# Layer-0 edge loop: the x1·sh1 products move to GpSimd through a four-slot buffer with its own semaphore, and the stitch phase's head gathers get a separate turn-taker

A Trainium2 kernel in raw Bass, reviewed for correctness before it was run.

## The reference

~~~python
import numpy as np
import jax
import jax.numpy as jnp
def _softmax(x, axis=-1):
    return jax.nn.softmax(x, axis=axis)
def _gelu(x):
    return jax.nn.gelu(x, approximate=True)
def _silu(x):
    return jax.nn.silu(x)
def _sigmoid(x):
    return jax.nn.sigmoid(x)
def _layernorm(x, axis=-1, eps=1e-05):
    m = jnp.mean(x, axis=axis, keepdims=True)
    v = jnp.var(x, axis=axis, keepdims=True)
    return (x - m) / jnp.sqrt(v + eps)
def _scatter_add(tgt, idx, src, axis=0):
    return tgt.at[idx].add(src)
def _segment_sum(src, seg, n):
    return jax.ops.segment_sum(src, seg, n)
kernel_name = 'mk_gnn_preln_d2_gnn_r8_1206c7'
def setup_inputs(seed: int=0):
    np.random.seed(seed)
    _w = jnp.asarray
    def _rec_inputs():
        import jax
        import jax.numpy as jnp
        _gk = jax.random.key(seed)
        x = -0.0003713 + 1 * jax.random.normal(jax.random.fold_in(_gk, 1), (12500, 256), jnp.float32)
        src = jax.random.randint(jax.random.fold_in(_gk, 2), (200000,), 0, 12500, jnp.int32)
        dst = jax.random.randint(jax.random.fold_in(_gk, 3), (200000,), 0, 12500, jnp.int32)
        _o = jnp.argsort(dst, stable=True)
        src = src[_o]
        dst = dst[_o]
        edge_attr_16 = -0.000153872 + 1.00011 * jax.random.normal(jax.random.fold_in(_gk, 12), (200000, 16), jnp.float32)
        edge_attr_4 = 0.0007022 + 0.999661 * jax.random.normal(jax.random.fold_in(_gk, 13), (200000, 4), jnp.float32)
        return (x, src, dst, edge_attr_16, edge_attr_4)
    x, src, dst, edge_attr_16, edge_attr_4 = _rec_inputs()
    def _L0_gnn_setup():
        import jax, jax.numpy as jnp
        import numpy as np
        N, E, C, R, HID = (6250, 62500, 64, 16, 64)
        key = jax.random.key(seed)
        ks = jax.random.split(key, 24)
        g = lambda k, shape, s=1.0: jax.random.normal(k, shape, dtype=jnp.float32) * s
        cs = C ** (-0.5)
        inp = {'h': g(ks[0], (N, 4 * C)), 'edge_index': jax.random.randint(ks[1], (2, E), 0, N), 'edge_sh': g(ks[2], (E, 4)), 'edge_rbf': g(ks[3], (E, R)), 'W_up0': g(ks[4], (C, C), cs), 'W_up1': g(ks[5], (C, C), cs), 'M1': g(ks[6], (R, HID), R ** (-0.5)), 'M2': g(ks[7], (HID, HID), HID ** (-0.5)), 'M3': g(ks[8], (HID, HID), HID ** (-0.5)), 'M4': g(ks[9], (HID, 4 * C), HID ** (-0.5)), 'W_lin0': g(ks[10], (C, C), cs), 'W_lin1': g(ks[11], (C, C), cs), 'Wsc0': g(ks[12], (C, C), cs), 'Wsc1': g(ks[13], (C, C), cs), 'Wc0': g(ks[14], (C, 5)), 'Wc1': g(ks[15], (C, 4)), 'WB0': g(ks[16], (C, C), cs), 'WB1': g(ks[17], (C, C), cs), 'gamma0': jnp.ones((C,), jnp.float32), 'beta0': jnp.zeros((C,), jnp.float32), 'gamma1': jnp.ones((C,), jnp.float32)}
        return inp
    _L0_gnn_all = _L0_gnn_setup()
    _L0_gnn_in = {k: v for k, v in _L0_gnn_all.items() if k in ('W_up0', 'W_up1', 'M1', 'M2', 'M3', 'M4', 'W_lin0', 'W_lin1', 'Wsc0', 'Wsc1', 'Wc0', 'Wc1', 'WB0', 'WB1', 'gamma0', 'beta0', 'gamma1')}
    del _L0_gnn_all
    def _L1_gnn_setup():
        import jax, jax.numpy as jnp
        import numpy as np
        N_NODES = 6250
        N_EDGES = 100000
        IN_FEATS = 256
        OUT_FEATS = 64
        HEADS = 4
        NEG_SLOPE = 0.2
        W_SCALE = 0.05
        def gat_layer(h, src, dst, W, al, ar, b):
            H, F = al.shape
            n = h.shape[0]
            feat = (h @ W).reshape(n, H, F)
            el = jnp.sum(feat * al[None], axis=-1)
            er = jnp.sum(feat * ar[None], axis=-1)
            e = jax.nn.leaky_relu(el[src] + er[dst], NEG_SLOPE)
            m = jax.ops.segment_max(e, dst, num_segments=n)
            ex = jnp.exp(e - m[dst])
            denom = jax.ops.segment_sum(ex, dst, num_segments=n)
            a = ex / denom[dst]
            msg = feat[src] * a[:, :, None]
            out = jax.ops.segment_sum(msg, dst, num_segments=n)
            out = out + b.reshape(1, H, F)
            out = jax.nn.elu(out)
            return out.reshape(n, H * F)
        key = jax.random.key(seed)
        ks = jax.random.split(key, 12)
        h = jax.random.normal(ks[0], (N_NODES, IN_FEATS), dtype=jnp.float32)
        src = jax.random.randint(ks[1], (N_EDGES,), 0, N_NODES, dtype=jnp.int32)
        dst = jax.random.randint(ks[2], (N_EDGES,), 0, N_NODES, dtype=jnp.int32)
        W1 = jax.random.normal(ks[3], (IN_FEATS, HEADS * OUT_FEATS), dtype=jnp.float32) * W_SCALE
        al1 = jax.random.normal(ks[4], (HEADS, OUT_FEATS), dtype=jnp.float32) * W_SCALE
        ar1 = jax.random.normal(ks[5], (HEADS, OUT_FEATS), dtype=jnp.float32) * W_SCALE
        b1 = jnp.zeros((HEADS * OUT_FEATS,), dtype=jnp.float32)
        W2 = jax.random.normal(ks[6], (HEADS * OUT_FEATS, HEADS * OUT_FEATS), dtype=jnp.float32) * W_SCALE
        al2 = jax.random.normal(ks[7], (HEADS, OUT_FEATS), dtype=jnp.float32) * W_SCALE
        ar2 = jax.random.normal(ks[8], (HEADS, OUT_FEATS), dtype=jnp.float32) * W_SCALE
        b2 = jnp.zeros((HEADS * OUT_FEATS,), dtype=jnp.float32)
        return {'h': h, 'src': src, 'dst': dst, 'W1': W1, 'al1': al1, 'ar1': ar1, 'b1': b1, 'W2': W2, 'al2': al2, 'ar2': ar2, 'b2': b2}
    _L1_gnn_all = _L1_gnn_setup()
    _L1_gnn_in = {k: v for k, v in _L1_gnn_all.items() if k in ('W1', 'al1', 'ar1', 'b1', 'W2', 'al2', 'ar2', 'b2')}
    del _L1_gnn_all
    return {'x': x, 'src': src, 'dst': dst, 'edge_attr_16': edge_attr_16, 'edge_attr_4': edge_attr_4, 'L0_gnn_W_up0': _L0_gnn_in['W_up0'], 'L0_gnn_W_up1': _L0_gnn_in['W_up1'], 'L0_gnn_M1': _L0_gnn_in['M1'], 'L0_gnn_M2': _L0_gnn_in['M2'], 'L0_gnn_M3': _L0_gnn_in['M3'], 'L0_gnn_M4': _L0_gnn_in['M4'], 'L0_gnn_W_lin0': _L0_gnn_in['W_lin0'], 'L0_gnn_W_lin1': _L0_gnn_in['W_lin1'], 'L0_gnn_Wsc0': _L0_gnn_in['Wsc0'], 'L0_gnn_Wsc1': _L0_gnn_in['Wsc1'], 'L0_gnn_Wc0': _L0_gnn_in['Wc0'], 'L0_gnn_Wc1': _L0_gnn_in['Wc1'], 'L0_gnn_WB0': _L0_gnn_in['WB0'], 'L0_gnn_WB1': _L0_gnn_in['WB1'], 'L0_gnn_gamma0': _L0_gnn_in['gamma0'], 'L0_gnn_beta0': _L0_gnn_in['beta0'], 'L0_gnn_gamma1': _L0_gnn_in['gamma1'], 'L1_gnn_W1': _L1_gnn_in['W1'], 'L1_gnn_al1': _L1_gnn_in['al1'], 'L1_gnn_ar1': _L1_gnn_in['ar1'], 'L1_gnn_b1': _L1_gnn_in['b1'], 'L1_gnn_W2': _L1_gnn_in['W2'], 'L1_gnn_al2': _L1_gnn_in['al2'], 'L1_gnn_ar2': _L1_gnn_in['ar2'], 'L1_gnn_b2': _L1_gnn_in['b2']}
def reference(x, src, dst, edge_attr_16, edge_attr_4, L0_gnn_W_up0, L0_gnn_W_up1, L0_gnn_M1, L0_gnn_M2, L0_gnn_M3, L0_gnn_M4, L0_gnn_W_lin0, L0_gnn_W_lin1, L0_gnn_Wsc0, L0_gnn_Wsc1, L0_gnn_Wc0, L0_gnn_Wc1, L0_gnn_WB0, L0_gnn_WB1, L0_gnn_gamma0, L0_gnn_beta0, L0_gnn_gamma1, L1_gnn_W1, L1_gnn_al1, L1_gnn_ar1, L1_gnn_b1, L1_gnn_W2, L1_gnn_al2, L1_gnn_ar2, L1_gnn_b2):
    import jax
    import jax.numpy as jnp
    def _L0_gnn_ref(h, edge_index, edge_sh, edge_rbf, W_up0, W_up1, M1, M2, M3, M4, W_lin0, W_lin1, Wsc0, Wsc1, Wc0, Wc1, WB0, WB1, gamma0, beta0, gamma1):
        import jax, jax.numpy as jnp
        import numpy as np
        N, E, C, R, HID = (6250, 62500, 64, 16, 64)
        n = h.shape[0]
        h0 = h[:, :C]
        h1 = h[:, C:].reshape(n, C, 3)
        up0 = h0 @ W_up0
        up1 = jnp.einsum('ncx,cd->ndx', h1, W_up1)
        r = jax.nn.silu(edge_rbf @ M1)
        r = jax.nn.silu(r @ M2)
        r = jax.nn.silu(r @ M3)
        tpw = (r @ M4).reshape(-1, 4, C)
        snd, rcv = (edge_index[0], edge_index[1])
        x0 = up0[snd]
        x1 = up1[snd]
        sh0 = edge_sh[:, 0]
        sh1 = edge_sh[:, 1:]
        inv3 = 1.0 / jnp.sqrt(jnp.float32(3.0))
        m0e = tpw[:, 0] * x0 * sh0[:, None] + tpw[:, 3] * jnp.einsum('ecx,ex->ec', x1, sh1) * inv3
        m1e = tpw[:, 1][:, :, None] * x0[:, :, None] * sh1[:, None, :] + tpw[:, 2][:, :, None] * x1 * sh0[:, None, None]
        msg0 = jax.ops.segment_sum(m0e, rcv, num_segments=n)
        msg1 = jax.ops.segment_sum(m1e, rcv, num_segments=n)
        A0 = msg0 @ W_lin0
        A1 = jnp.einsum('ncx,cd->ndx', msg1, W_lin1)
        sc0 = h0 @ Wsc0
        sc1 = jnp.einsum('ncx,cd->ndx', h1, Wsc1)
        vv = jnp.sum(A1 * A1, -1)
        B0 = Wc0[:, 0] * A0 + Wc0[:, 1] * A0 * A0 + Wc0[:, 2] * vv + Wc0[:, 3] * A0 ** 3 + Wc0[:, 4] * A0 * vv
        B1 = (Wc1[:, 0] + Wc1[:, 1] * A0 + Wc1[:, 2] * A0 * A0 + Wc1[:, 3] * vv)[..., None] * A1
        o0 = B0 @ WB0 + sc0
        o1 = jnp.einsum('ncx,cd->ndx', B1, WB1) + sc1
        eps = jnp.float32(1e-05)
        mu = jnp.mean(o0, 0)
        xc = o0 - mu
        var = jnp.mean(xc * xc, 0)
        n0 = xc * jax.lax.rsqrt(var + eps) * gamma0 + beta0
        nrm1 = jnp.mean(jnp.sum(o1 * o1, -1) / 3.0, 0)
        n1 = o1 * (jax.lax.rsqrt(nrm1 + eps) * gamma1)[None, :, None]
        return jnp.concatenate([n0, n1.reshape(n, 3 * C)], -1)
    def _L1_gnn_ref(h, src, dst, W1, al1, ar1, b1, W2, al2, ar2, b2):
        import jax, jax.numpy as jnp
        import numpy as np
        N_NODES = 6250
        N_EDGES = 100000
        IN_FEATS = 256
        OUT_FEATS = 64
        HEADS = 4
        NEG_SLOPE = 0.2
        W_SCALE = 0.05
        def gat_layer(h, src, dst, W, al, ar, b):
            H, F = al.shape
            n = h.shape[0]
            feat = (h @ W).reshape(n, H, F)
            el = jnp.sum(feat * al[None], axis=-1)
            er = jnp.sum(feat * ar[None], axis=-1)
            e = jax.nn.leaky_relu(el[src] + er[dst], NEG_SLOPE)
            m = jax.ops.segment_max(e, dst, num_segments=n)
            ex = jnp.exp(e - m[dst])
            denom = jax.ops.segment_sum(ex, dst, num_segments=n)
            a = ex / denom[dst]
            msg = feat[src] * a[:, :, None]
            out = jax.ops.segment_sum(msg, dst, num_segments=n)
            out = out + b.reshape(1, H, F)
            out = jax.nn.elu(out)
            return out.reshape(n, H * F)
        h = gat_layer(h, src, dst, W1, al1, ar1, b1)
        h = gat_layer(h, src, dst, W2, al2, ar2, b2)
        return h
    edge_index = jnp.stack([src, dst])
    h = jnp.maximum(_layernorm(x, axis=-1), 0.0)
    x = x + _L0_gnn_ref(h, edge_index, edge_attr_4, edge_attr_16, L0_gnn_W_up0, L0_gnn_W_up1, L0_gnn_M1, L0_gnn_M2, L0_gnn_M3, L0_gnn_M4, L0_gnn_W_lin0, L0_gnn_W_lin1, L0_gnn_Wsc0, L0_gnn_Wsc1, L0_gnn_Wc0, L0_gnn_Wc1, L0_gnn_WB0, L0_gnn_WB1, L0_gnn_gamma0, L0_gnn_beta0, L0_gnn_gamma1)
    h = jnp.maximum(_layernorm(x, axis=-1), 0.0)
    x = x + _L1_gnn_ref(h, src, dst, L1_gnn_W1, L1_gnn_al1, L1_gnn_ar1, L1_gnn_b1, L1_gnn_W2, L1_gnn_al2, L1_gnn_ar2, L1_gnn_b2)
    return x
_drawn_inputs = setup_inputs
def setup_inputs(seed=0):
    import zlib
    import numpy as np
    out = dict(_drawn_inputs(seed))
    spreads = {'L0_gnn_gamma0': (1.0, 0.2),
     'L0_gnn_beta0': (0.0, 0.1),
     'L0_gnn_gamma1': (1.0, 0.2),
     'L1_gnn_b1': (0.0, 0.1),
     'L1_gnn_b2': (0.0, 0.1)}
    factors = {'L1_gnn_al1': 8.0, 'L1_gnn_ar1': 60.555, 'L1_gnn_al2': 64.0, 'L1_gnn_ar2': 196.394}
    for name, (base, spread) in spreads.items():
        noise = np.random.default_rng([zlib.crc32(name.encode()), seed]).standard_normal(out[name].shape)
        drawn = base * np.exp(spread * noise) if base else spread * noise
        out[name] = jnp.asarray(drawn.astype(out[name].dtype))
    for name, factor in factors.items():
        out[name] = (out[name] * factor).astype(out[name].dtype)
    return out
~~~

## The kernel before

This version passed the check below.

Parts that the change does not touch are left out, as marked.

~~~python
from contextlib import ExitStack, contextmanager
import numpy as np
import concourse.bass as bass
from concourse import mybir
F32, I32, BF16 = mybir.dt.float32, mybir.dt.int32, mybir.dt.bfloat16
ALU, ACT = mybir.AluOpType, mybir.ActivationFunctionType
P = 128
N, E, C, H, HID, R = 12500, 200000, 64, 4, 64, 16
D = 4 * C
NT = 104
NP_ = NT * P
NB = 2
NG = NT // NB
K = 4
W = NB * P
HALF = 4 * P
FULL = N // W
LAST = N - FULL * W
SBT = 32
SB = -(-E // (SBT * P))
T = SB * SBT
EP = T * P
TG = 14
TP = T // TG
CH = EP // P
GR = D + 2 * H
SPARE = 4
BIG = 1.0e30
SKIP = float(1 << 22)
EPS = 1e-5
assert NG % K == 0 and FULL % K == 0 and K * NB == 8 and T == TG * TP and EP == P * CH and T % 8 == 0
class Signal:
    def __init__(self, sem, per=1, inc=1, ahead=0):
        self.sem, self.per, self.inc, self.base = sem, per, inc, ahead * per * inc
    def at(self, i, k=None, back=0):
        k = (self.per if k is None else k) - back * self.per
        return i * (self.per * self.inc) + (self.base + k * self.inc)
    def wait(self, eng, i, k=None, back=0):
        eng.wait_ge(self.sem, self.at(i, k, back))
    def prime(self, eng):
        eng.sem_inc(self.sem, self.base)
# ... lines 42 to 44 left out
class Turns:
# ... lines 46 to 63 left out
    def dma(self, eng, *instructions):
        if self.queue is not None:
            self.queue.append(Step(self._dma, (eng, instructions), (16 * len(instructions), 0), 2.5))
        else:
            self._dma(eng, instructions)
    def pool_dma(self, pool, instructions, eng=None, beside=()):
        if self.queue is not None:
            self.queue.append(Step(self._pool_dma, (pool, instructions, eng, beside),
# ... lines 72 to 87 left out
    def _pool_dma(self, pool, instructions, eng, beside):
# ... lines 89 to 97 left out
        self.last = (0, 1) if beside else (1,)
    def begin(self, per, i):
        self.base = [x + y for x, y in zip(self.base, self.n)]
        self.n, self.last = [0, 0], tuple(s for s in (0, 1) if self.base[s])
# ... lines 102 to 126 left out
def chains_loop(nc, chains, count, bodies):
    K = len(chains)
# ... lines 129 to 146 left out
    side_by_side([parts(k, count - 1)[1] for k in range(K)])
def bc(ap, dim, shape):
    return ap.unsqueeze(dim).to_broadcast(shape)
class Shared:
    pass
def program(nc, a, out):
# ... lines 153 to 155 left out
    with top:
# ... lines 157 to 160 left out
        def sb(ctx, name, shape, dt=F32):
            return ctx.enter_context(nc.sbuf_tensor(unique(name), shape, dt))
        def pb(ctx, name, shape, dt=F32):
            return ctx.enter_context(nc.psum_tensor(unique(name), shape, dt))
        def sem(name):
            return top.enter_context(nc.semaphore(name))
        def dram(name, shape, dt=F32):
            return nc.dram_tensor(name, shape, dt, kind="Internal").ap()
# ... lines 169 to 215 left out
def structure(nc, q):
# ... lines 217 to 230 left out
    with ExitStack() as c:
# ... lines 232 to 271 left out
        t.step(V, lambda: V.tensor_tensor_scan(cum[:, :], cnt[:, :], zero[:, :], 0.0, ALU.add, ALU.add))
        t.step(TE, lambda: TE.matmul(pre[:, :], q.upper[:, :], cum[:, P - 1:P], start=True, stop=True))
        t.step(V, lambda: V.tensor_scalar(cum[:, :], cum[:, :], pre[:, 0:1], None, ALU.add))
        t.step(V, lambda: V.tensor_scalar(cum[:, :], cum[:, :], float(T - 1), None, ALU.min))
        t.step(TE, lambda: TE.transpose(hist[:, :], cum[:, :], q.ident[:, :]))
        t.step(V, lambda: V.tensor_copy(q.cut_f[:, :], hist[:, :]), lambda: V.tensor_copy(q.cut_idx[:, :], hist[:, :]))
        t.step(G, lambda: G.iota(q.node_id[:, :], pattern=[[P, P]], base=0, channel_multiplier=1))
        t.step(V, lambda: V.memset(q.upto[:, :], 0.0))
        for src, dst in ((lp, q.lastpos), (same, q.whole)):
# ... lines 281 to 313 left out
def layer0_nodes(nc, q):
    V, S, G, TE, SP, a, sb, pb = q.V, q.S, q.G, q.TE, q.SP, q.a, q.sb, q.pb
    chains = [Turns(q.sem(f"t_nodes{k}"), q.sem(f"t_nodes{k}_pool")) for k in range(K)]
    with ExitStack() as c:
        wup = sb(c, "wup", [C, 2, C])
        xin = a["x"].rearrange("(i k p) d -> i p k d", k=NB, p=P)
        table = q.table0.rearrange("(i k p) d -> i p k d", k=NB, p=P)
        def chain(t):
            x, z = (sb(c, n, [P, NB, D]) for n in ("x", "z"))
# ... lines 323 to 330 left out
            def body(i):
                here = bass.ds(i * NB, NB)
                t.step(V, lambda: V.tensor_copy(ixc[:, :], q.cut_idx[:, here]))
                t.pool_dma(G, [lambda k=k: G.indirect_dma_start(out=ends[:, k, :], out_offset=None, in_=a["dst_rows"],
                               in_offset=bass.IndirectOffsetOnAxis(ap=ixc[:, k:k + 1], axis=0)) for k in range(NB)],
                           SP, [lambda: SP.dma_start(x[:, :, :], xin[i, :, :, :])])
                t.step(V, lambda: V.tensor_tensor(le[:, :, :], ends[:, :, :], bc(q.node_id[:, here], 2, [P, NB, P]), ALU.is_le))
                t.step(V, lambda: V.tensor_reduce(q.upto[:, here], le[:, :, :], mybir.AxisListType.X, ALU.add))
                norm_rows(t, V, S, q, x, z, st, mv, rs)
# ... lines 340 to 343 left out
                t.step(TE, *[lambda k=k, pl=pl: TE.matmul(pU[k][:, pl * C:(pl + 1) * C], hT[:, pl, k * P:(k + 1) * P],
                                                          wup[:, min(pl, 1), :], start=True, stop=True)
                             for k in range(NB) for pl in range(4)])
                t.step(S, *[lambda k=k: S.activation(up[:, k, :], pU[k], ACT.Copy) for k in range(NB)])
                t.dma(SP, lambda: SP.dma_start(table[i, :, :, :], up[:, :, :]),
                      lambda: SP.dma_start(q.hT_d[:, :, bass.ds(i * W, W)], hT[:, :, :]))
            return body
        bodies = [chain(t) for t in chains]
# ... lines 352 to 357 left out
def node_edges(nc, q):
    V, TE, SP, sb, pb = q.V, q.TE, q.SP, q.sb, q.pb
    t = Turns(q.sem("t_ends"), q.sem("t_ends_pool"))
    with ExitStack() as c:
        cum, cut, cnt, beg, non = (sb(c, n, [P, P]) for n in ("cum_e", "cut_e", "cnt_e", "beg_e", "non_e"))
# ... lines 363 to 372 left out
        t.step(V, lambda: V.tensor_tensor(beg[:, :], beg[:, :], non[:, :], ALU.add))
        t.step(V, lambda: V.tensor_scalar(non[:, :], cnt[:, :], 0.0, None, ALU.is_gt))
        t.step(TE, *[lambda k=k, m=m: TE.transpose(tr[:, k, :], m[:, :], q.ident[:, :])
                     for k, m in enumerate((cum, beg, non))])
        t.step(V, lambda: V.tensor_copy(q.row_idx[:, :], tr[:, 0, :]),
               lambda: V.tensor_copy(q.first_idx[:, :], tr[:, 1, :]),
               lambda: V.tensor_copy(q.some[:, :], tr[:, 2, :]))
        t.end(nc)
def plane(z, k, pl):
    return z[:, k, 0:C] if pl == 0 else z[:, k, C + pl - 1:D:3]
def layer0_edges(nc, q):
    a, sb, pb = q.a, q.sb, q.pb
    B = 4
    with ExitStack() as c:
        m1 = sb(c, "m1", [2 * R, 2 * HID])
        m23 = sb(c, "m23", [2 * HID, 2, 2 * HID])
        m4 = sb(c, "m4", [2 * HID, D])
        at = sb(c, "at", [2 * R, B, HALF])
        sh = sb(c, "sh", [P, B, 8, 4])
        ix = sb(c, "ix", [P, B, 8], I32)
        gb = sb(c, "gb", [P, B, 8, 4, C])
        r = sb(c, "r", [P, 2, HALF])
        r3 = sb(c, "r3", [P, 2, HALF])
        t02 = sb(c, "t02", [P, 2, 4, 2, C])
        sel = sb(c, "sel", [P, 2, 4, P])
        msg = sb(c, "msg", [P, 2, 4, 4, C])
        tmp = sb(c, "tmp", [P, 4, 3, C])
        qd = sb(c, "qd", [P, 4, C])
        p1 = sb(c, "p1", [P, 4, C])
        ost = sb(c, "ost", [P, 2, 4, D])
        pm = [pb(c, f"pm{k}", [P, HALF]) for k in range(2)]
        pt = [pb(c, f"pt{k}", [P, 4, D]) for k in range(2)]
        po = pb(c, "po", [P, 4, D])
        t = Turns(q.sem("t_w0"), q.sem("t_w0_pool"))
        V, SP, S = q.V, q.SP, q.S
        t.step(V, lambda: V.memset(m1[:, :], 0.0), lambda: V.memset(m23[:, :, :], 0.0))
        t.dma(SP, *[lambda g=g: SP.dma_start(m1[g * R:(g + 1) * R, g * HID:(g + 1) * HID], a["L0_gnn_M1"]) for g in range(2)],
              *[lambda g=g, n=n: SP.dma_start(m23[g * HID:(g + 1) * HID, n, g * HID:(g + 1) * HID], a[f"L0_gnn_M{n + 2}"])
                for g in range(2) for n in range(2)],
              *[lambda g=g: SP.dma_start(m4[g * HID:(g + 1) * HID, :], a["L0_gnn_M4"]) for g in range(2)])
        t.step(V, lambda: V.tensor_scalar(m4[:, 3 * C:D], m4[:, 3 * C:D], float(np.float32(1.0) / np.sqrt(np.float32(3.0))), None, ALU.mult))
        t.end(nc)
        s_at = [Signal(q.sem(f"at{g}"), inc=16) for g in range(B)]
        s_at[0].base = 16
        s_sh = [Signal(q.sem(f"sh{g}"), inc=16) for g in range(B)]
        s_ix = [Signal(q.sem(f"ix{g}"), inc=16) for g in range(B)]
        s_g = [Signal(q.sem(f"g{g}"), per=8, inc=16) for g in range(B)]
        s_mm = Signal(q.sem("mm"), per=3 * B)
        s_si = Signal(q.sem("si"), per=3 * B)
        s_mm.base = s_si.base = 3
        s_t = Signal(q.sem("t"), per=2 * B)
        s_ts = Signal(q.sem("ts"), per=2 * B)
        s_msg = Signal(q.sem("msg"), per=2 * B, ahead=1)
        s_sum = Signal(q.sem("sum"), per=2 * B, ahead=1)
        s_ev = Signal(q.sem("ev"), per=2 * B, ahead=1)
        s_st = [Signal(q.sem(f"st{k}"), per=B, inc=16, ahead=1) for k in range(2)]
        dv = Signal(q.sem("dv"), per=2 * B * 8)
        out_v = q.sums0_x.rearrange("(b j p) c -> b p j c", j=4, p=P)
        with nc.Block() as block:
            @block.sync
            def _(eng):
                for s in s_st:
                    s.prime(eng)
                def load(i, g):
                    eng.dma_start(ix[:, g, :], a["src_cols"][i * B + g, :, :]).then_inc(s_ix[g].sem, 16)
                    eng.dma_start(at[:, g, :], a["rbf"][i * B + g, :, :]).then_inc(s_at[g].sem, 16)
                    eng.dma_start(sh[:, g, :, :].rearrange("p t k -> p (t k)"), a["sh"][i * B + g, :, :]).then_inc(s_sh[g].sem, 16)
                def store(i, k):
                    s_ev.wait(eng, i, k)
                    eng.nop(nofuse=True)
                    eng.dma_start(out_v[i * (2 * B) + (k - 1), :, :, :], ost[:, k % 2, :, :]).then_inc(s_st[k % 2].sem, 16)
                for g in range(B):
                    load(0, g)
                with eng.Fori(0, SB) as i:
                    for g in range(B):
                        store(i, 2 * g + 1)
                        store(i, 2 * g + 2)
                        s_msg.wait(eng, i, 2 * g + 2)
                        eng.nop(nofuse=True)
                        load(i + 1, g)
                for k in (1, 2):
                    store(SB - 1, 2 * B + k)
                    s_st[k % 2].wait(eng, SB - 1, B + 1)
                for g in range(B):
                    for s in (s_ix[g], s_sh[g]):
                        s.wait(eng, SB)
                    eng.wait_ge(s_at[g].sem, 16 * (SB + 1))
            @block.gpsimd
            def _(eng):
                with eng.Fori(0, SB) as i:
                    for g in range(B):
                        s_ix[g].wait(eng, i)
                        s_msg.wait(eng, i, 2 * g + 2, back=1)
                        eng.nop(nofuse=True)
                        for j in range(8):
                            eng.indirect_dma_start(out=gb[:, g, j, :, :].rearrange("p a c -> p (a c)"), out_offset=None,
                                                   in_=q.table0[:, :],
                                                   in_offset=bass.IndirectOffsetOnAxis(ap=ix[:, g, j:j + 1], axis=0)).then_inc(s_g[g].sem, 16)
            @block.tensor
            def _(eng):
                s_sum.prime(eng)
                def mlp(n, g, parity):
                    lhsT, rhs = ((m1[:, :], at[:, g, :]), (m23[:, 0, :], r[:, 0, :]), (m23[:, 1, :], r[:, 1, :]))[n]
                    eng.matmul(pm[parity][:, :], lhsT, rhs, start=True, stop=True).then_inc(s_mm.sem, 1)
                def paths(g, half):
                    for j in range(4):
                        h0 = HID * half
                        ins = eng.matmul(pt[half][:, j, :], r3[h0:h0 + HID, g % 2, j * P:(j + 1) * P],
                                         m4[h0:h0 + HID, :], start=True, stop=True)
                    ins.then_inc(s_t.sem, 1)
                def sums(i, k):
                    s_msg.wait(eng, i, k - 2)
                    s_ev.wait(eng, i, k - 1)
                    for j in range(4):
                        ins = eng.matmul(po[:, j, :], sel[:, k % 2, j, :], msg[:, k % 2, j, :, :].rearrange("p a c -> p (a c)"),
                                         start=True, stop=True)
                    ins.then_inc(s_sum.sem, 1)
                eng.wait_ge(s_at[0].sem, 16)
                for n in range(3):
# ... lines 492 to 494 left out
                with eng.Fori(0, SB) as i:
                    for g in range(B):
# ... lines 497 to 499 left out
                        mlp(0, (g + 1) % B, x % 2)
                        s_msg.wait(eng, i, 2 * g - 1)
                        paths(g, 0)
                        s_si.wait(eng, i, x + 1)
                        mlp(1, (g + 1) % B, (x + 1) % 2)
                        sums(i, 2 * g + 1)
                        s_msg.wait(eng, i, 2 * g)
                        paths(g, 1)
                        s_si.wait(eng, i, x + 2)
# ... lines 509 to 513 left out
            def _(eng):
# ... lines 515 to 518 left out
                def scaled(i, g, half):
                    k = 2 * g + 1 + half
                    s_t.wait(eng, i, k)
                    s_msg.wait(eng, i, k - 2)
                    for j in range(4):
                        ins = eng.activation(t02[:, half, j, :, :],
                                             pt[half][:, j, :].rearrange("p (a c) -> p a c", c=C)[:, 0:3:2, :],
                                             ACT.Copy, scale=sh[:, g, 4 * half + j, 0:1])
                    ins.then_inc(s_ts.sem, 1)
                def evac(i, k):
# ... lines 529 to 536 left out
                with eng.Fori(0, SB) as i:
                    for g in range(B):
                        x = 3 * g
                        s_mm.wait(eng, i, x + 1)
                        silu(0, g + 1, x % 2)
                        s_sh[g].wait(eng, i)
                        scaled(i, g, 0)
                        s_mm.wait(eng, i, x + 2)
# ... lines 545 to 547 left out
                        s_mm.wait(eng, i, x + 3)
                        silu(2, g + 1, x % 2)
                        evac(i, 2 * g + 2)
                for k in (1, 2):
                    evac(SB - 1, 2 * B + k)
            @block.vector
            def _(eng):
                eng.memset(sel[:, :, :, :], 0.0)
                eng.memset(msg[:, :, :, :, :], 0.0).then_inc(s_msg.sem, s_msg.base)
                with eng.Fori(0, SB) as i:
                    n = 0
                    def own(ins):
                        nonlocal n
                        n += 1
                        ins.then_inc(dv.sem, 1)
                        return n
                    for k in range(1, 2 * B + 1):
                        g, half, b = (k - 1) // 2, (k - 1) % 2, k % 2
                        ts = slice(4 * half, 4 * half + 4)
                        x0 = gb[:, g, ts, 0, :]
                        x1 = gb[:, g, ts, 1:4, :]
                        s1 = bc(sh[:, g, ts, 1:4], 3, [P, 4, 3, C])
                        w = pt[half][:, :, :].rearrange("p t (a c) -> p t a c", c=C)
                        s_sum.wait(eng, i, k)
                        eng.tensor_tensor(sel[:, b, :, :], bc(q.lastpos[:, bass.ds(i * SBT + 4 * (k - 1), 4)], 2, [P, 4, P]),
                                          bc(q.iota_f[:, :], 1, [P, 4, P]), ALU.is_equal)
                        if half == 0:
                            s_g[g].wait(eng, i)
                            s_sh[g].wait(eng, i)
                        s_msg.wait(eng, i, k - 1)
                        k1 = own(eng.tensor_tensor(tmp[:, :, :, :], x1, s1, ALU.mult))
                        dv.wait(eng, i, k1)
                        k2 = own(eng.tensor_tensor(qd[:, :, :], tmp[:, :, 0, :], tmp[:, :, 1, :], ALU.add))
                        dv.wait(eng, i, k2)
                        k3 = own(eng.tensor_tensor(qd[:, :, :], qd[:, :, :], tmp[:, :, 2, :], ALU.add))
                        s_ts.wait(eng, i, k)
                        k4 = own(eng.tensor_tensor(p1[:, :, :], x0, w[:, :, 1, :], ALU.mult))
                        dv.wait(eng, i, k3)
                        k5 = own(eng.tensor_tensor(qd[:, :, :], qd[:, :, :], w[:, :, 3, :], ALU.mult))
                        dv.wait(eng, i, k4)
                        k6 = own(eng.tensor_tensor(msg[:, b, :, 1:4, :], bc(p1[:, :, :], 2, [P, 4, 3, C]), s1, ALU.mult))
                        k7 = own(eng.tensor_tensor(tmp[:, :, :, :], x1, bc(t02[:, half, :, 1, :], 2, [P, 4, 3, C]), ALU.mult))
                        k8 = own(eng.tensor_tensor(msg[:, b, :, 0, :], x0, t02[:, half, :, 0, :], ALU.mult))
                        dv.wait(eng, i, k7)
                        eng.tensor_tensor(msg[:, b, :, 1:4, :], msg[:, b, :, 1:4, :], tmp[:, :, :, :], ALU.add)
                        dv.wait(eng, i, k8)
                        eng.tensor_tensor(msg[:, b, :, 0, :], msg[:, b, :, 0, :], qd[:, :, :], ALU.add).then_inc(s_msg.sem, 1)
                    assert n == dv.per
def stitch(nc, q, sums, cw, name):
    V, S, G, TE, SP, sb, pb = q.V, q.S, q.G, q.TE, q.SP, q.sb, q.pb
    gat = cw > D
    base, skip = (sums, 0) if gat else (q.sums0_x, q.spare)
    t = Turns(q.sem("t_" + name), q.sem("t_" + name + "_pool"))
    CK = T // 4
    with ExitStack() as c:
        tl, hd, cp = (sb(c, f"{n}_{name}", [TP, TG, cw]) for n in ("tl", "hd", "cp"))
        tT = sb(c, "tT_" + name, [P, 2, T])
        cb = sb(c, "cb_" + name, [P, 2, 1 + T])
        ps = [pb(c, f"ps{k}_{name}", [P, 4, P]) for k in range(2)]
        t.dma(SP, lambda: SP.dma_start(tl[:, :, :], sums.rearrange("(g p e) c -> p g e c", p=TP, e=P)[:, :, P - 1, :]))
        t.pool_dma(G, [lambda g=g: G.indirect_dma_start(out=hd[:, g, :], out_offset=None, in_=base,
                   element_offset=skip, in_offset=bass.IndirectOffsetOnAxis(ap=q.head_idx[:, g:g + 1], axis=0)) for g in range(TG)])
        def groups(w, to_psum, from_psum):
            for g0 in range(0, TG, 2 * w):
                sets = [range(g, min(g + w, TG)) for g in (g0, g0 + w) if g < TG]
                t.step(TE, *[m for x, gs in enumerate(sets) for g in gs for m in to_psum(ps[x], g, g - gs[0])])
                for x, gs in enumerate(sets):
                    t.step(V, *[m for g in gs for m in from_psum(ps[x], g, g - gs[0])])
        groups(2, lambda p, g, y: [lambda j=j: TE.transpose(p[:, 2 * y + j, 0:TP], tl[:, g, j * P:(j + 1) * P], q.ident[:TP, :TP])
                                   for j in range(2)],
               lambda p, g, y: [lambda: V.tensor_copy(tT[:, :, g * TP:(g + 1) * TP], p[:, 2 * y:2 * y + 2, 0:TP])])
        t.step(V, lambda: V.memset(cb[:, :, 0:1], 0.0))
        if gat:
            dT, mT, al, gm = (sb(c, f"{n}_{name}", [H, T]) for n in ("dT", "mT", "al", "gm"))
            cd, cm = (sb(c, f"{n}_{name}", [H, 1 + T]) for n in ("cd", "cm"))
            gB = sb(c, "gB_" + name, [P, T])
            hs = sb(c, "hs_" + name, [H, D])
            groups(2, lambda p, g, y: [lambda j=j: TE.transpose(p[:H, 2 * y + j, 0:TP], tl[:, g, D + j * H:D + (j + 1) * H], q.ident[:TP, :TP])
                                       for j in range(2)],
                   lambda p, g, y: [lambda: V.tensor_copy(dT[:, g * TP:(g + 1) * TP], p[:H, 2 * y, 0:TP]),
                                    lambda: V.tensor_copy(mT[:, g * TP:(g + 1) * TP], p[:H, 2 * y + 1, 0:TP])])
            t.step(V, lambda: V.tensor_scalar(gm[:, :], q.whole[:H, :], BIG, -BIG, ALU.mult, ALU.add),
                   lambda: V.memset(cd[:, 0:1], 0.0), lambda: V.memset(cm[:, 0:1], -BIG))
            t.step(V, lambda: V.tensor_tensor_scan(cm[:, 1:], gm[:, :], mT[:, :], -BIG, ALU.add, ALU.max))
            t.step(V, lambda: V.tensor_tensor(al[:, :], mT[:, :], cm[:, 1:], ALU.subtract),
                   lambda: V.tensor_tensor(gm[:, :], cm[:, 0:T], cm[:, 1:], ALU.subtract))
            t.step(V, lambda: V.tensor_scalar(gm[:, :], gm[:, :], 0.0, None, ALU.min))
            t.step(S, lambda: S.activation(al[:, :], al[:, :], ACT.Exp), lambda: S.activation(gm[:, :], gm[:, :], ACT.Exp))
            t.step(V, lambda: V.tensor_tensor(gm[:, :], gm[:, :], q.whole[:H, :], ALU.mult))
            t.step(V, lambda: V.tensor_tensor(dT[:, :], dT[:, :], al[:, :], ALU.mult))
            t.step(V, lambda: V.tensor_tensor_scan(cd[:, 1:], gm[:, :], dT[:, :], 0.0, ALU.mult, ALU.add))
            t.step(V, lambda: V.tensor_copy(hs[:, :].rearrange("h (k c) -> h k c", c=C), bc(q.ident[:H, :H], 2, [H, H, C])))
            pf = pb(c, "pf_" + name, [P, 2, 512])
            for j in range(2):
                for x in range(4):
                    xs = slice(x * CK, (x + 1) * CK)
                    t.step(TE, lambda j=j, xs=xs: TE.matmul(pf[:, 0, 0:CK], hs[:, j * P:(j + 1) * P], al[:, xs], start=True, stop=True),
                           lambda j=j, xs=xs: TE.matmul(pf[:, 1, 0:CK], hs[:, j * P:(j + 1) * P], gm[:, xs], start=True, stop=True))
                    t.step(V, lambda j=j, xs=xs: V.tensor_tensor(tT[:, j, xs], tT[:, j, xs], pf[:, 0, 0:CK], ALU.mult),
                           lambda xs=xs: V.tensor_copy(gB[:, xs], pf[:, 1, 0:CK]))
                t.step(V, lambda j=j: V.tensor_tensor_scan(cb[:, j, 1:], gB[:, :], tT[:, j, :], 0.0, ALU.mult, ALU.add))
        else:
            t.step(V, *[lambda j=j: V.tensor_tensor_scan(cb[:, j, 1:], q.whole[:, :], tT[:, j, :], 0.0, ALU.mult, ALU.add)
                        for j in range(2)])
        xs = lambda g: slice(g * TP, (g + 1) * TP)
        groups(2, lambda p, g, y: [lambda j=j: TE.transpose(p[:TP, 2 * y + j, :], cb[:, j, xs(g)], q.ident[:, :]) for j in range(2)],
               lambda p, g, y: [lambda: V.tensor_copy(cp[:, g, 0:D].rearrange("p (j c) -> p j c", j=2), p[:TP, 2 * y:2 * y + 2, :])])
        if gat:
            groups(2, lambda p, g, y: [lambda j=j, m=m: TE.transpose(p[:TP, 2 * y + j, 0:H], m[:, xs(g)], q.ident[:H, :H])
                                       for j, m in enumerate((cd, cm))],
                   lambda p, g, y: [lambda: V.tensor_copy(cp[:, g, D:GR].rearrange("p (j c) -> p j c", j=2), p[:TP, 2 * y:2 * y + 2, 0:H])])
        if gat:
            mx = sb(c, "mx_" + name, [TP, TG, H])
            heads = lambda x: x[:, :, 0:D].rearrange("p g (h c) -> p g h c", c=C)
            t.step(V, lambda: V.tensor_tensor(mx[:, :, :], hd[:, :, D + H:GR], cp[:, :, D + H:GR], ALU.max))
            for x in (hd, cp):
                t.step(V, lambda x=x: V.tensor_tensor(x[:, :, D + H:GR], x[:, :, D + H:GR], mx[:, :, :], ALU.subtract))
                t.step(S, lambda x=x: S.activation(x[:, :, D + H:GR], x[:, :, D + H:GR], ACT.Exp))
                t.step(V, *[lambda x=x, g=g: V.tensor_tensor(heads(x)[:, g, :, :], heads(x)[:, g, :, :],
                                                             bc(x[:, g, D + H:GR], 2, [TP, H, C]), ALU.mult) for g in range(TG)],
                       lambda x=x: V.tensor_tensor(x[:, :, D:D + H], x[:, :, D:D + H], x[:, :, D + H:GR], ALU.mult))
        t.step(V, lambda: V.tensor_tensor(hd[:, :, :], hd[:, :, :], cp[:, :, :], ALU.add))
        t.pool_dma(G, [lambda g=g: G.indirect_dma_start(out=base, element_offset=skip, out_offset=bass.IndirectOffsetOnAxis(ap=q.fix_idx[:, g:g + 1], axis=0),
                                                    in_=hd[:, g, :], in_offset=None, bounds_check=EP - 1, oob_is_err=False)
                   for g in range(TG)])
        t.end(nc)
def node_rows(t, q, base, skip, i, ixn, rows, beside=()):
    V, G = q.V, q.G
    t.step(V, lambda: V.tensor_copy(ixn[:, :], q.row_idx[:, bass.ds(i * NB, NB)]))
    t.pool_dma(G, [lambda k=k: G.indirect_dma_start(out=rows[:, k, :], out_offset=None, in_=base, element_offset=skip,
               in_offset=bass.IndirectOffsetOnAxis(ap=ixn[:, k:k + 1], axis=0)) for k in range(NB)], q.SP, beside)
def layer0_update(nc, q):
    V, S, G, TE, SP, a, sb, pb = q.V, q.S, q.G, q.TE, q.SP, q.a, q.sb, q.pb
    chains = [Turns(q.sem(f"t_upd{k}"), q.sem(f"t_upd{k}_pool")) for k in range(K)]
    t0 = chains[0]
    with ExitStack() as c:
# ... lines 684 to 690 left out
        def chain(t):
# ... lines 692 to 701 left out
            def body(i, width=W):
                node_rows(t, q, q.sums0_x, q.spare, i, ixn, rows,
                          [lambda: SP.dma_start(bh[C:P, :, :], q.hT_d[:, :, bass.ds(i * W, W)])])
                t.step(V, lambda: V.tensor_tensor(rows[:, :, :], rows[:, :, :], bc(q.some[:, bass.ds(i * NB, NB)], 2, [P, NB, D]), ALU.mult))
                t.step(TE, *[lambda j=j, k=k: TE.transpose(pG[j][:, k * P:(k + 1) * P], rows[:, k, j * P:(j + 1) * P], q.ident[:, :])
                             for j in range(2) for k in range(NB)])
                t.step(S, *[lambda j=j: S.activation(gT[:, j, :], pG[j], ACT.Copy) for j in range(2)])
                t.step(TE, *[lambda pl=pl: TE.matmul(pA[pl], wl[C * (pl % 2):C * (pl % 2) + C, min(pl, 1), :],
                                                     gT[C * (pl % 2):C * (pl % 2) + C, pl // 2, :], start=True, stop=True) for pl in range(4)])
                t.step(S, lambda: S.activation(a0[:, :], pA[0], ACT.Copy),
                       lambda: S.activation(a0s[:, :], pA[0], ACT.Square),
# ... lines 713 to 722 left out
                t.step(V, stt(bh[0:C, 0, :], vv[:, :], 2, pp[:, :]),
                       *[lambda x=x: V.tensor_tensor(bh[0:C, 1 + x, :], rr[:, :], pA[1 + x], ALU.mult) for x in range(3)])
                t.step(TE, *[lambda pl=pl: TE.matmul(pO[pl], ws[:, min(pl, 1), :], bh[:, pl, :], start=True, stop=True) for pl in range(4)])
                if width:
                    t.step(V, lambda: V.bn_stats(bst[:, bass.ds(i, 1), :].rearrange("p a b -> p (a b)"), pO[0][:, 0:width]))
                    t.step(S, *[lambda x=x: S.activation(sq[:, x, 0:width], pO[1 + x][:, 0:width], ACT.Square,
                                                         accum_out=ss[:, x, bass.ds(i, 1)]) for x in range(3)])
                t.step(S, *[lambda pl=pl: S.activation(oT[:, pl, :], pO[pl], ACT.Copy) for pl in range(4)])
                t.dma(SP, lambda: SP.dma_start(q.oT_d[:, :, bass.ds(i * W, W)], oT[:, :, :]))
            return body
        bodies = [chain(t) for t in chains]
# ... lines 734 to 753 left out
class Features:
    @staticmethod
    def weights(t, q, c, n):
# ... lines 757 to 763 left out
        for k in range(2):
            t.step(V, lambda k=k: V.tensor_tensor(wt[:, :, :], w[:, :, 0:D], bc(alr[:, k, :], 1, [P, 2, D]), ALU.mult))
            t.step(V, lambda k=k: V.tensor_reduce(w[:, :, D + k * H:D + (k + 1) * H],
                                                  wt[:, :, :].rearrange("p j (h c) -> p j h c", c=C), mybir.AxisListType.X, ALU.add))
        return w
    def __init__(self, t, q, c, w, banks):
# ... lines 770 to 772 left out
        self.er = q.sb(c, "er_p", [P, NB, H])
        self.ix = q.sb(c, "ix_p", [P, NB], I32)
        self.pZ = [b[:, 0:W] for b in banks]
        self.pF = [b[:, 0:D + 2 * H] for b in banks]
    def emit(self, i, z, func):
        t, q = self.t, self.q
        V, S, TE, SP = q.V, q.S, q.TE, q.SP
# ... lines 780 to 837 left out
def gat_edges(nc, q, n):
    a, sb, pb = q.a, q.sb, q.pb
    FR = D + H
    NQ = SBT // 4
    with ExitStack() as c:
# ... lines 843 to 868 left out
        out_v = q.sums1.rearrange("(b j p) c -> b p j c", j=4, p=P)
        def over(eng, body, first=None):
            if first:
                first()
# ... lines 873 to 877 left out
        PREP = (NQ - 2, NQ - 1)
        with nc.Block() as block:
            @block.sync
            def _(eng):
# ... lines 882 to 886 left out
                def indices(s, p):
                    eng.dma_start(ix[:, p, :].rearrange("p (g j) -> p g j", j=8),
                                  a["src_cols"].rearrange("(s g) p j -> s p g j", g=4)[s, :, :, :]).then_inc(s_ix[p].sem, 16)
                def body(s, i, p, last):
                    if not last:
# ... lines 892 to 901 left out
                over(eng, body, first)
                s_ix[1].wait(eng, SB // 2)
                for s in s_st:
                    s.wait(eng, SB - 1)
            @block.gpsimd
            def _(eng):
                def body(s, i, p, last):
                    s_ix[p].wait(eng, i)
                    for k in range(1, NQ + 1):
                        s_sum.wait(eng, s, 2 * k, back=2)
                        eng.nop(nofuse=True)
                        for j in range(4 * k - 4, 4 * k):
                            eng.indirect_dma_start(out=gb[:, p, j, :], out_offset=None, in_=q.table1[:, :],
                                                   in_offset=bass.IndirectOffsetOnAxis(ap=ix[:, p, j:j + 1], axis=0)).then_inc(s_g[p].sem, 16)
                over(eng, body)
            @block.tensor
            def _(eng):
# ... lines 919 to 929 left out
                def body(s, i, p, last):
                    for k in range(1, NQ + 1):
                        s_msg.wait(eng, s, k)
                        for x in range(2):
                            s_ev.wait(eng, s, 2 * k + x - 3)
# ... lines 935 to 942 left out
            def _(eng):
                s_ev.prime(eng)
                def el_side_by_side(s, i, p):
                    s_g[p].wait(eng, i)
                    eng.activation(elc[:, :, :], gb[:, p, :, D:FR].rearrange("p t h -> p h t"), ACT.Copy).then_inc(s_elc.sem, 1)
                    s_d.wait(eng, s)
                    eng.activation(ww[:, :], ee[:, :], ACT.Exp).then_inc(s_w.sem, 1)
# ... lines 950 to 970 left out
            def _(eng):
                eng.wait_ge(s_er, 16 * H)
                def weights(s):
                    er_s = er[:, bass.ds(s, 1), :].rearrange("p a e -> p (a e)")
                    f_m, b_m = (m[:, bass.ds(s, 1), :].rearrange("p a e -> p (a e)") for m in (q.start_f, q.start_b))
                    s_elT.wait(eng, s)
                    eng.tensor_tensor_scan(fs[:, :], f_m, pE[:, :], -BIG, ALU.add, ALU.max).then_inc(dv.sem, 1)
                    eng.tensor_tensor(ee[:, :], pE[:, :], er_s, ALU.add).then_inc(dv.sem, 1)
                    dv.wait(eng, s, 1)
                    eng.tensor_tensor_scan(mm_[:, ::-1], b_m, fs[:, ::-1], -BIG, ALU.add, ALU.max).then_inc(dv.sem, 1)
                    dv.wait(eng, s, 2)
                    eng.scalar_tensor_tensor(ee[:, :], ee[:, :], 0.2, ee[:, :], ALU.mult, ALU.max).then_inc(dv.sem, 1)
                    dv.wait(eng, s, 3)
                    eng.tensor_tensor(mm_[:, :], mm_[:, :], er_s, ALU.add).then_inc(dv.sem, 1)
                    dv.wait(eng, s, 5)
                    eng.scalar_tensor_tensor(mm_[:, :], mm_[:, :], 0.2, mm_[:, :], ALU.mult, ALU.max).then_inc(dv.sem, 1)
                    dv.wait(eng, s, 6)
                    eng.tensor_tensor(ee[:, :], ee[:, :], mm_[:, :], ALU.subtract).then_inc(s_d.sem, 1)
                def body(s, i, p, last):
                    s_we.wait(eng, s)
                    for k in range(1, NQ + 1):
# ... lines 992 to 995 left out
                        f = gb[:, p, tl, 0:D].rearrange("p t (h c) -> p t h c", c=C)
                        eng.tensor_tensor(f, f, bc(gb[:, p, tl, D:FR], 3, [P, 4, H, C]), ALU.mult).then_inc(s_msg.sem, 1)
                        if k == PREP[0] and not last:
                            weights(s + 1)
# ... lines 1000 to 1042 left out
def kernel(**inputs):
# ... lines 1044 to 1067 left out
    a = {k: nc.dram_tensor("in_" + k, v.shape, _mybir.dt.from_np(v.dtype), kind="ExternalInput").ap() for k, v in arrays.items()}
    out = nc.dram_tensor("out", (NP_, D), F32, kind="ExternalOutput").ap()
# ... lines 1070 to 1073 left out
~~~

## The change

The Vector engine carries most of the layer-0 edge work, so its first product, `x1 * s1`, is handed to GpSimd. GpSimd writes it into the new buffer `dots`, four half-groups deep, and signals each product through `s_dot`. Within a trip, each group's products except the last's are issued after the next group's gathers, so the gathers stay ahead. In `stitch`, the indirect loads of `hd` leave the serial chain `t` for their own `heads_in`, so they overlap the transposes and scans, and Vector waits for them just before `hd` is first used.

~~~diff
--- before.py
+++ after.py
@@ -395,8 +395,9 @@
         r3 = sb(c, "r3", [P, 2, HALF])
         t02 = sb(c, "t02", [P, 2, 4, 2, C])
         sel = sb(c, "sel", [P, 2, 4, P])
         msg = sb(c, "msg", [P, 2, 4, 4, C])
+        dots = sb(c, "dots", [P, 4, 4, 3, C])
         tmp = sb(c, "tmp", [P, 4, 3, C])
         qd = sb(c, "qd", [P, 4, C])
         p1 = sb(c, "p1", [P, 4, C])
         ost = sb(c, "ost", [P, 2, 4, D])
@@ -416,8 +417,9 @@
         s_at[0].base = 16
         s_sh = [Signal(q.sem(f"sh{g}"), inc=16) for g in range(B)]
         s_ix = [Signal(q.sem(f"ix{g}"), inc=16) for g in range(B)]
         s_g = [Signal(q.sem(f"g{g}"), per=8, inc=16) for g in range(B)]
+        s_dot = Signal(q.sem("dot"), per=2 * B)
         s_mm = Signal(q.sem("mm"), per=3 * B)
         s_si = Signal(q.sem("si"), per=3 * B)
         s_mm.base = s_si.base = 3
         s_t = Signal(q.sem("t"), per=2 * B)
@@ -425,9 +427,10 @@
         s_msg = Signal(q.sem("msg"), per=2 * B, ahead=1)
         s_sum = Signal(q.sem("sum"), per=2 * B, ahead=1)
         s_ev = Signal(q.sem("ev"), per=2 * B, ahead=1)
         s_st = [Signal(q.sem(f"st{k}"), per=B, inc=16, ahead=1) for k in range(2)]
-        dv = Signal(q.sem("dv"), per=2 * B * 8)
+        dv = Signal(q.sem("dv"), per=2 * B * 7)
+        s1_of = lambda g, ts: bc(sh[:, g, ts, 1:4], 3, [P, 4, 3, C])
         out_v = q.sums0_x.rearrange("(b j p) c -> b p j c", j=4, p=P)
         with nc.Block() as block:
             @block.sync
             def _(eng):
@@ -458,17 +461,30 @@
                         s.wait(eng, SB)
                     eng.wait_ge(s_at[g].sem, 16 * (SB + 1))
             @block.gpsimd
             def _(eng):
+                def gathers(i, g):
+                    s_ix[g].wait(eng, i)
+                    s_msg.wait(eng, i, 2 * g + 2, back=1)
+                    eng.nop(nofuse=True)
+                    for j in range(8):
+                        eng.indirect_dma_start(out=gb[:, g, j, :, :].rearrange("p a c -> p (a c)"), out_offset=None,
+                                               in_=q.table0[:, :],
+                                               in_offset=bass.IndirectOffsetOnAxis(ap=ix[:, g, j:j + 1], axis=0)).then_inc(s_g[g].sem, 16)
+                def products(i, g):
+                    s_g[g].wait(eng, i)
+                    s_sh[g].wait(eng, i)
+                    for k in (2 * g + 1, 2 * g + 2):
+                        ts = slice(4 * ((k - 1) % 2), 4 * ((k - 1) % 2) + 4)
+                        s_msg.wait(eng, i, k - 4)
+                        eng.nop(nofuse=True)
+                        eng.tensor_tensor(dots[:, k % 4, :, :, :], gb[:, g, ts, 1:4, :], s1_of(g, ts), ALU.mult).then_inc(s_dot.sem, 1)
                 with eng.Fori(0, SB) as i:
-                    for g in range(B):
-                        s_ix[g].wait(eng, i)
-                        s_msg.wait(eng, i, 2 * g + 2, back=1)
-                        eng.nop(nofuse=True)
-                        for j in range(8):
-                            eng.indirect_dma_start(out=gb[:, g, j, :, :].rearrange("p a c -> p (a c)"), out_offset=None,
-                                                   in_=q.table0[:, :],
-                                                   in_offset=bass.IndirectOffsetOnAxis(ap=ix[:, g, j:j + 1], axis=0)).then_inc(s_g[g].sem, 16)
+                    gathers(i, 0)
+                    for g in range(1, B):
+                        gathers(i, g)
+                        products(i, g - 1)
+                    products(i, B - 1)
             @block.tensor
             def _(eng):
                 s_sum.prime(eng)
                 def mlp(n, g, parity):
@@ -565,22 +581,21 @@
                         g, half, b = (k - 1) // 2, (k - 1) % 2, k % 2
                         ts = slice(4 * half, 4 * half + 4)
                         x0 = gb[:, g, ts, 0, :]
                         x1 = gb[:, g, ts, 1:4, :]
-                        s1 = bc(sh[:, g, ts, 1:4], 3, [P, 4, 3, C])
+                        s1 = s1_of(g, ts)
                         w = pt[half][:, :, :].rearrange("p t (a c) -> p t a c", c=C)
                         s_sum.wait(eng, i, k)
                         eng.tensor_tensor(sel[:, b, :, :], bc(q.lastpos[:, bass.ds(i * SBT + 4 * (k - 1), 4)], 2, [P, 4, P]),
                                           bc(q.iota_f[:, :], 1, [P, 4, P]), ALU.is_equal)
                         if half == 0:
                             s_g[g].wait(eng, i)
                             s_sh[g].wait(eng, i)
                         s_msg.wait(eng, i, k - 1)
-                        k1 = own(eng.tensor_tensor(tmp[:, :, :, :], x1, s1, ALU.mult))
-                        dv.wait(eng, i, k1)
-                        k2 = own(eng.tensor_tensor(qd[:, :, :], tmp[:, :, 0, :], tmp[:, :, 1, :], ALU.add))
+                        s_dot.wait(eng, i, k)
+                        k2 = own(eng.tensor_tensor(qd[:, :, :], dots[:, k % 4, :, 0, :], dots[:, k % 4, :, 1, :], ALU.add))
                         dv.wait(eng, i, k2)
-                        k3 = own(eng.tensor_tensor(qd[:, :, :], qd[:, :, :], tmp[:, :, 2, :], ALU.add))
+                        k3 = own(eng.tensor_tensor(qd[:, :, :], qd[:, :, :], dots[:, k % 4, :, 2, :], ALU.add))
                         s_ts.wait(eng, i, k)
                         k4 = own(eng.tensor_tensor(p1[:, :, :], x0, w[:, :, 1, :], ALU.mult))
                         dv.wait(eng, i, k3)
                         k5 = own(eng.tensor_tensor(qd[:, :, :], qd[:, :, :], w[:, :, 3, :], ALU.mult))
@@ -597,16 +612,17 @@
     V, S, G, TE, SP, sb, pb = q.V, q.S, q.G, q.TE, q.SP, q.sb, q.pb
     gat = cw > D
     base, skip = (sums, 0) if gat else (q.sums0_x, q.spare)
     t = Turns(q.sem("t_" + name), q.sem("t_" + name + "_pool"))
+    heads_in = Turns(q.sem("t_hd_" + name), q.sem("t_hd_" + name + "_pool"))
     CK = T // 4
     with ExitStack() as c:
         tl, hd, cp = (sb(c, f"{n}_{name}", [TP, TG, cw]) for n in ("tl", "hd", "cp"))
         tT = sb(c, "tT_" + name, [P, 2, T])
         cb = sb(c, "cb_" + name, [P, 2, 1 + T])
         ps = [pb(c, f"ps{k}_{name}", [P, 4, P]) for k in range(2)]
         t.dma(SP, lambda: SP.dma_start(tl[:, :, :], sums.rearrange("(g p e) c -> p g e c", p=TP, e=P)[:, :, P - 1, :]))
-        t.pool_dma(G, [lambda g=g: G.indirect_dma_start(out=hd[:, g, :], out_offset=None, in_=base,
+        heads_in.pool_dma(G, [lambda g=g: G.indirect_dma_start(out=hd[:, g, :], out_offset=None, in_=base,
                    element_offset=skip, in_offset=bass.IndirectOffsetOnAxis(ap=q.head_idx[:, g:g + 1], axis=0)) for g in range(TG)])
         def groups(w, to_psum, from_psum):
             for g0 in range(0, TG, 2 * w):
                 sets = [range(g, min(g + w, TG)) for g in (g0, g0 + w) if g < TG]
@@ -655,8 +671,9 @@
         if gat:
             groups(2, lambda p, g, y: [lambda j=j, m=m: TE.transpose(p[:TP, 2 * y + j, 0:H], m[:, xs(g)], q.ident[:H, :H])
                                        for j, m in enumerate((cd, cm))],
                    lambda p, g, y: [lambda: V.tensor_copy(cp[:, g, D:GR].rearrange("p (j c) -> p j c", j=2), p[:TP, 2 * y:2 * y + 2, 0:H])])
+        heads_in.wait(V)
         if gat:
             mx = sb(c, "mx_" + name, [TP, TG, H])
             heads = lambda x: x[:, :, 0:D].rearrange("p g (h c) -> p g h c", c=C)
             t.step(V, lambda: V.tensor_tensor(mx[:, :, :], hd[:, :, D + H:GR], cp[:, :, D + H:GR], ALU.max))
~~~

## The check

The check is the build for the chip, then a run in the instruction-level simulator with its race detector on. The run must end, and the outputs must be finite and agree with the reference within bounds. The ways it can end:

A. it passes
B. a data race: two accesses to the same memory (SBUF, PSUM or DRAM) that nothing orders, a PSUM bank conflict among them
C. a semaphore race: a wait that different increments can meet, or an increment or clear that is not ordered with a wait and can change what the wait sees
D. deadlock or hang: instructions wait on each other for ever, whether the build finds the cycle, the simulator stops, or the run times out
E. NaN or inf turns up in an output or on the way
F. wrong values: finite, but they differ from the reference by more than the check allows
G. a read of memory that was never written or still holds another tile's data, or an access out of bounds
H. the build refuses the kernel: no space, an operand or instruction that the hardware rules do not allow, or a check of the builder such as low-precision accumulation
I. the chip stops the program with an error

## The review, before the run

**`dots` slots.** GpSimd writes slot `k % 4`, and Vector reads it in k2 and k3. With eight half-groups per trip the slots run 1,2,3,0,1,2,3,0, so the previous user of a slot is always k-4, across trips too.
- Read after write is ordered by `s_dot.wait(eng, i, k)`, value 8i+k. GpSimd adds one per product, eight per trip, starting from zero.
- Write after read is ordered by `s_msg.wait(eng, i, k - 4)`, value 8i+8+k-4. At i=0, k=1 that is 5, and Vector's memset already gave 8. At k=5 it needs message 1 of the same trip. Message k-4 is incremented after `dv` waits that cover k3, so the reads are finished.

**Inputs of the GpSimd product.** `products` waits for `s_g[g]` at 128(i+1), all eight gathers, and for `s_sh[g]` at 16(i+1).
- `gb[g]` is refilled only after message 2g+2 of the old trip. That message follows `s_dot` for 2g+2, so GpSimd has read it.
- `sh[g]` is reloaded by sync after `s_msg.wait(eng, i, 2 * g + 2)`, which covers the new reader the same way. No second load on `s_sh[g]` or `s_ix[g]` can be in flight while an older wait is open.

**Deadlock.** GpSimd's order is G0, G1, P0, G2, P1, G3, P2, P3.
- Each gather of trip i needs only messages and loads that depend on trip i-1. The latest is G3, which needs message 8 of i-1. Its product was issued at the end of trip i-1.
- P2 needs messages 1 and 2, which need P0. P3 needs messages 3 and 4, which need P1. Both are earlier in the queue.
- `load(i, 3)` needs store 8 of i-1, hence message 6 of i-1. TensorE and ScalarE waits are unchanged. There is no cycle.

**Vector's own hazards after k1 is removed.** `own` is called seven times per half-group (k2 to k8), and `per=2 * B * 7` matches the assert.
- `qd` is rewritten by k2 after `s_msg.wait(k - 1)`, behind its last reader. k3 and k5 wait for k2 and k3.
- `tmp` is now written only by k7. Its reader in the previous half-group precedes the `s_msg` increment in the same in-order queue. The final adds wait for k7 and k8.

**Operands and space.** The GpSimd multiply takes the same fp32 three-free-dimension patterns Vector took. All are in SBUF, so the Trainium skill's PSUM page, which bars GpSimd from PSUM, is respected. In the layer-0 edge loop no GpSimd instruction reads what another GpSimd compute instruction wrote. `dots` costs 4·4·3·64·4 = 12 KiB per partition. The other visible buffers here total about 80 KiB, and a generous guess for the persistent masks stays below the 208 KiB the SBUF page gives as usable. Products and sum order are unchanged, so numerics hold.

**`stitch`.** `tl` is still awaited by the first transpose through `t`. `heads_in.wait(V)` stands before the first use of `hd` in both branches: `mx` when `gat`, otherwise the add. ScalarE reaches `hd` only after a Vector step of `t`. The final scatter into `base` waits for the last Vector step, which follows the `heads_in` wait, so it is ordered after the gathers' reads. `cp`, `cb` and the PSUM tiles keep their order in `t`.

**Least trust.** The `heads_in` gathers used to wait for the `tl` load, which followed sync's store waits. Now they start at once, reading `base` and writing `hd` over memory the edge phase freed. That relies on the join at the end of `nc.Block()`, whose code is not shown. Sync's drain of trailing loads before the block ends is consistent with such a join. `Turns.wait` is also in omitted lines, but its use fits the class. Semaphores grow by one plus two per stitch, which should fit in the 256 on the core, of which some are reserved.

Chances: A 0.87, B 0.05, C 0.01, D 0.02, E 0.005, F 0.01, G 0.01, H 0.02, I 0.005.
Forecast: A.

## The result

The version passed the check.

## Which parts matter

Each of these was run through the same check:

- the change without its part at lines 462 to 470 (from `with eng.Fori(0, SB) as i:`) of the kernel before: deadlocked ("DeadlockException: Deadlock detected! / simulate(): machine quiescent with 22 timeline(s) still parked — deadlock: /   core 0 I-10671: parked on SemWait { wait: SyncWait { sync_type: semaphore, id: 122, ant_name: Some("ix0"), wait_mode: sem_ge_reg, wait_value: None, wait_reg: Some("Pool_tmp_1408") }, receive_overhead_ns: 8 }")
- the change without its part at lines 608 to 659 (from `t.pool_dma(G, [lambda g=g: G.indirect_dma_start(out=hd[:, g, :], out_o`) of the kernel before: passed the check

## Why

The change moves one product per half-group from Vector to GpSimd. It holds because each direction of the hand-over has its own count.

**Vector reads `dots` after GpSimd writes it.** `s_dot` starts at zero with eight counts per trip. Half-group k waits for 8i+k through `s_dot.wait(eng, i, k)`. `products` is called for g = 0 to 3 with two half-groups each, so GpSimd adds eight per trip, in the order of k.

The run with the GpSimd loop left as before decides that these products are needed. GpSimd then only gathers, while Vector keeps its wait on `s_dot`.
- In trip 0 Vector's k=1 comes to `s_dot` ≥ 1, which nothing increments. Message 1 never comes, so `s_msg` stays at its base of 8.
- In trip 0 Sync comes to `s_msg.wait(eng, i, 2 * g + 2)` for g=0, which needs 10 and stands before `load(i + 1, g)`. Sync cannot pass it.
- GpSimd's trip-0 gathers need at most `s_msg` = 8 and the preloaded indices. In trip 1, g=0, it waits for `ix0` at 32, which only that unissued load can supply.

GpSimd waits for Sync, Sync for Vector, and Vector for an increment that no instruction makes. The tool names the GpSimd end, a wait on `ix0`. The trip and the other two ends come from the count; the message does not print them.

**GpSimd reuses a slot after Vector has read it.** The slot is `k % 4`, so its previous user is k-4, across trips as well. `s_msg.wait(eng, i, k - 4)` needs 8i+8+k-4. Message k-4 is signalled after the `dv` waits that cover k2 and k3 of that half-group, the only readers of `dots`.

This wait is not redundant. Counting messages from the start without the base of 8, the gathers issued just before `products(i, g)` guarantee message 8i+2g-4 for g below 3. Half-group 2g+1 needs 8i+2g-3, one more. Writing k-5 would allow an overwrite during a read (not run).

**Inputs of the product.** `s_g[g]` is awaited at 128(i+1), all eight gathers, and `s_sh[g]` at 16(i+1). Refills of `gb[:, g]` and `sh[:, g]` wait for message 2g+2 of the old trip. That message needs `s_dot` for 2g+2, so the new reader is covered with no further semaphore.

**Vector's own counts.** Seven calls of `own` remain per half-group, and `dv` has `per=2 * B * 7`. Keeping the old factor of 8 would trip `assert n == dv.per`, 56 against 64 (not run). `tmp` now has one writer per half-group, k7. It comes after `s_msg.wait(eng, i, k - 1)`, hence after the last reader in the previous half-group.

**`stitch`.** The head gathers run on `heads_in`. `heads_in.wait(V)` stands before the first use of `hd` in both branches, and the later readers of `hd` follow a Vector step of `t`. The run with the gathers back on `t` and no such wait also passed, so this split is not needed for a correct result. Moved gathers without the wait were not run; Vector could then read `hd` before its rows land.

The runs do not settle whether each single wait is needed, nor whether the change is faster.

## On a chip

The pass does not show a gain in time. By the Trainium skill's SBUF page, a Vector instruction with two SBUF inputs and a GpSimd instruction that reads SBUF exclude each other on the shared read port. Vector's SBUF adds and the new products may therefore block each other; no timing is shown.

## The review in hindsight

The forecast was right. Two steps decided it. One was the slot count, "the previous user of a slot is always k-4, across trips too", matched against the `s_msg` wait with its base of 8. The other was listing GpSimd's order and showing that every product a message needs is earlier in the queue.

One step in the deadlock part is incomplete: "`load(i, 3)` needs store 8 of i-1, hence message 6 of i-1". That load also stands behind `s_msg.wait(eng, i, 2 * g + 2)` with g=3, which needs message 8 of trip i-1. The review quotes this wait elsewhere, and the conclusion stands, since products 7 and 8 of trip i-1 are issued before trip i begins.

It placed least trust in the early start of the `heads_in` gathers. The full version passed with them, and the run with the gathers back on `t` passed too, so nothing shown bears that doubt out.

## What to carry to other kernels

When part of one engine's work moves to another through a ring of slots, count both directions: the consumer's wait on the new semaphore and the producer's wait for the slot's previous reader. Check whether waits already in the producer's queue reach that reader; here they fell short by at least one message. If the producer side is missing, the reported park may be engines away: here the tool named a GpSimd wait on an index load, while the missing increment was on `s_dot`. Update the per-trip totals of every semaphore whose increments changed.
